# A change to a kernel

A Trainium2 kernel in raw Bass for eight cores. Each change is traced through the code before it is run; then its result is given, and at the end why.

## The inputs

From the reference program:

~~~python
kernel_name = 'mk_flamingo_gated_d1_seqx_r8_f29c62'
~~~

The reference program's inputs, by name, type and shape, before any split over the cores:

~~~text
x: float32 [16, 128, 128]
ctx_1024: float32 [16, 77, 128]
g_xattn: float32 [1]
g_ffn: float32 [1]
L0_xattn_Wq: float32 [128, 128]
L0_xattn_Wkv: float32 [128, 256]
L0_xattn_Wproj: float32 [128, 128]
L0_xattn_q_gamma: float32 [8]
L0_xattn_k_gamma: float32 [8]
L0_ffn_Wg: float32 [128, 8]
L0_ffn_bg: float32 [8]
L0_ffn_W1: float32 [8, 128, 512]
L0_ffn_b1: float32 [8, 512]
L0_ffn_W3: float32 [8, 128, 512]
L0_ffn_b3: float32 [8, 512]
L0_ffn_W2: float32 [8, 512, 128]
L0_ffn_b2: float32 [8, 128]
~~~

## The kernel

This version passes the check below. Parts that the changes do not touch are left out, as marked.

~~~python
import numpy as np
import concourse.bass as bass
from concourse import mybir
from concourse.alu_op_type import AluOpType as ALU
from contextlib import ExitStack
CORES = 8
BATCHES = 16
NB = BATCHES // CORES
P = 128
D = 128
T = NB * P
HEADS = 16
HD = D // HEADS
KEYS = 77
KP = KEYS + 1
FF = 512
EXPERTS = 8
FB = FF // P
UNITS = EXPERTS * FB
EW = 3 * FF
SLOT = 32
ROWG = P // SLOT
BLK = HEADS // ROWG
VPITCH = SLOT + HD
NK = NB * KEYS
LN_EPS, RMS_EPS, TOP_EPS = 1e-5, 1e-6, 1e-6
PAIRS = UNITS // 2
EP = FB // 2
LAG = 3
FFB = 4
NCH = 3
A_COLS = dict(wkv=2 * D, ctxT=NB * KP, wq=D, xT=T)
B_COLS = dict(gq=HD, gk=HD, bg=EXPERTS, iota=EXPERTS, wg=EXPERTS, b1=UNITS, b3=UNITS, b2=D,
              wp=D)
def places(cols):
    at, start = {}, 0
    for name, width in cols.items():
        at[name] = slice(start, start + width)
        start += width
    return at, start
A_AT, A_W = places(A_COLS)
B_AT, B_W = places(B_COLS)
XT_AT, WP_AT = A_AT["xT"].start, B_AT["wp"].start
PLAIN = (0, EXPERTS - 1)
SPLIT = EXPERTS - len(PLAIN)
POOL_FIRST = [(2, 1), (2, 2), (3, 0), (3, 1)]
POOL_LO = {2: [(4, 0)], 3: [(4, 1), (3, 2)], 4: [(5, 0)], 5: [(5, 1)], 6: [(6, 0)], 7: [(6, 1), (4, 2)], 8: [(5, 2)], 9: [(6, 2)]}
HB, LEAD = 4, 2
WARM = dict(on=5, sq=5, xn=4)
HOLD = dict(start=(2 * P,) * 3, norm=(4 * P, 4 * P, 2 * P))
FIRST_STEPS, STEPS = 6, 3
LOADS = [(1, 0), (1, 1), (0, 0), (0, 1), (0, 2), (1, 2)] + [(e, k) for e in range(2, EXPERTS) for k in range(NCH)]
AHEAD = 3
HELD = 6
ADDED = (6, 7, 9, 11, 13, 15)
def piece(k):
    return slice(k * FF, (k + 1) * FF)
def build(nc, in_a, in_b, in_g, in_w, c_rows, out):
    f32, f32r, u32 = mybir.dt.float32, mybir.dt.float32r, mybir.dt.uint32
    ACT, AX = mybir.ActivationFunctionType, mybir.AxisListType
    with ExitStack() as stack:
        def sb(name, shape, dt=f32):
            return stack.enter_context(nc.sbuf_tensor(name, shape, dt))
        def sem(name):
            return stack.enter_context(nc.semaphore(name))
# ... lines 66 to 69 left out
        bg, wg = (b_sb[:, B_AT[n]] for n in ("bg", "wg"))
# ... lines 71 to 75 left out
        w_raw = sb("w_raw", [P, EXPERTS, EW])
        w_hi, w_lo = sb("w_hi", [P, SPLIT, EW], f32r), sb("w_lo", [P, SPLIT, EW], f32r)
# ... lines 78 to 82 left out
        of_head, of_row, of_dim = sb("of_head", [P, HEADS]), sb("of_row", [P, BLK]), sb("of_dim", [P, HD])
# ... lines 84 to 87 left out
        ksq, kln, ky, kt, kg, kn = (sb(n, [P, NK]) for n in ("ksq", "kln", "ky", "kt", "kg", "kn"))
        early = sb("early", [P, 3, NB, P])
        xsq, qsq, qln = (early[:, i, :, :] for i in range(3))
        qy, qt, qg, qS = (sb(n, [P, NB, P]) for n in ("qy", "qt", "qg", "qS"))
        kbd = sb("kbd", [P, NB, BLK, KEYS])
        m_t, mS = sb("m_t", [P, NB, P]), sb("mS", [P, NB, P], f32r)
        va, ones = sb("va", [KEYS, NB, ROWG, BLK * VPITCH]), sb("ones", [KEYS, BLK * VPITCH])
        wide = sb("wide", [P, NB * ROWG, BLK * P])
        probs = wide[0:KEYS, :, :].rearrange("p (b r) t -> p b r t", b=NB)
        rden, oT = sb("rden", [P, NB, P]), sb("oT", [P, NB, P])
        wpg, wpc, wsum, wmean = sb("wpg", [P, D]), sb("wpc", [P, D]), sb("wsum", [P, 1]), sb("wmean", [P, 1])
        csq, xn = sb("csq", [P, NB, D + 1]), sb("xn", [P, NB, D])
        eps_root, neg_half = sb("eps_root", [P, 1]), sb("neg_half", [P, 1])
        csum, rx = sb("csum", [P, NB]), sb("rx", [P, NB])
        x2 = sb("x2", [P, NB, P])
        x2h, x2l = sb("x2h", [P, T], f32r), sb("x2l", [P, T], f32r)
        lg, ex, pr = (sb(n, [P, NB, EXPERTS]) for n in ("lg", "ex", "pr"))
        r4, s4 = sb("r4", [P, NB]), sb("s4", [P, NB])
        top, topi, topf = sb("top", [P, NB, 8]), sb("topi", [P, NB, 8], u32), sb("topf", [P, NB, 2])
        e12, cw = sb("e12", [P, NB, 2, EXPERTS]), sb("cw", [P, NB, EXPERTS])
        cT = sb("cT", [EXPERTS, T])
        cbc, hf = wide[:, 0:EXPERTS // 2, :].rearrange("p g (k t) -> p (g k) t", k=2), wide[:, EXPERTS // 2:EXPERTS // 2 + FFB, :]
        hh, hl = sb("hh", [P, HB, 2 * T], f32r), sb("hl", [P, HB, 2 * T], f32r)
        yt, acc = early[:, 0:2, :, :].rearrange("p e b t -> p e (b t)"), early[:, 2, :, :].rearrange("p b t -> p (b t)")
        bank = [stack.enter_context(nc.psum_tensor(f"bank{i}", [P, 512], f32)) for i in range(8)]
        cm_ps, xc_ps, q_ps, k_ps = bank[0][:, 0:D], bank[7][:, 0:T], [bank[1][:, 0:P], bank[2][:, 0:P]], bank[3][:, 0:NK]
        msq_ps, msk_ps, v_ps = [bank[4][:, 0:P], bank[5][:, 0:P]], bank[6][:, 0:NK], bank[0][0:KEYS, 0:T]
        max_ps = [[bank[3], bank[6], bank[4], bank[7]], [bank[5], bank[3], bank[6], bank[5]]]
        mT_ps = [bank[0][:, 0:P], bank[2][:, 0:P]]
        score = [[bank[1], bank[2], bank[4], bank[7]], [bank[5], bank[3], bank[6], bank[0]]]
        o_ps = [bank[1][:, 0:P], bank[4][:, 0:P]]
        den_ps = [bank[1][:, P:2 * P], bank[5][:, 0:P]]
        c_eps, c_ps = [bank[7][:, 0:D + 1], bank[2][:, 0:D + 1]], [bank[7][:, 0:D], bank[2][:, 0:D]]
        x2T_ps = [bank[6][:, 0:P], bank[7][:, 0:P]]
        lg_ps = bank[2][:, 0:NB * EXPERTS]
        cT_ps, acc_ps = bank[6][0:EXPERTS, T:2 * T], bank[3][:, 0:T]
# ... lines 124 to 126 left out
        y_ps = [bank[6 + e % 2][:, 0:T] for e in range(EXPERTS)]
        a_in, xT_in, b_in, wp_in, g_in, out_done = (
            sem(n) for n in ("a_in", "xT_in", "b_in", "wp_in", "g_in", "out_done"))
        w_in = [[sem(f"w_in{e}_{k}") for k in range(NCH)] for e in range(EXPERTS)]
        hi_done = [sem(f"hi_done{e}") for e in range(EXPERTS)]
        lo_done = [sem(f"lo_done{e}") for e in range(EXPERTS)]
        low_done = sem("low_done")
        init, one_done, id_done, half_done, mt_init, pool_init, center_done, head_done, row_done, pick_done, tanh_done = (
            sem(n) for n in ("init", "one_done", "id_done", "half_done", "mt_init", "pool_init", "center_done", "head_done", "row_done", "pick_done",
                             "tanh_done"))
        dve_step = sem("dve_step")
        cm_full, wc_done, k_full, xc_full, q_full, v_full = (
            sem(n) for n in ("cm_full", "wc_done", "k_full", "xc_full", "q_full", "v_full"))
        ksq_done, xsq_done, qsq_done, v_done = (sem(n) for n in ("ksq_done", "xsq_done", "qsq_done", "v_done"))
        msk_full, msq_full = sem("msk_full"), sem("msq_full")
        kln_done, ky_done, kt_done, kg_done, ku_done, kn_done, kbd_done = (
            sem(n) for n in ("kln_done", "ky_done", "kt_done", "kg_done", "ku_done", "kn_done", "kbd_done"))
        kbd1_done = sem("kbd1_done")
        qln_done, qy_done, qt_done, qg_done, qu_done, qS_done = (
            sem(n) for n in ("qln_done", "qy_done", "qt_done", "qg_done", "qu_done", "qS_done"))
        max_full, max_done = [sem(f"max_full{b}") for b in range(NB)], [sem(f"max_done{b}") for b in range(NB)]
        mT_full = sem("mT_full")
        mS_done, mS1_done = sem("mS_done"), sem("mS1_done")
        score_full, probs_done = sem("score_full"), sem("probs_done")
        den_full, o_full, rden_done, oT_done = (sem(n) for n in ("den_full", "o_full", "rden_done", "oT_done"))
        wpg_done, wpc_done = sem("wpg_done"), sem("wpc_done")
        c_full, csum_done, rx_done, xn_done, x2T_full, x2_done = (
            sem(n) for n in ("c_full", "csum_done", "rx_done", "xn_done", "x2T_full", "x2_done"))
        x2h_done, x2l_done, lg_full, lg_done, ex_done, route_step = (
            sem(n) for n in ("x2h_done", "x2l_done", "lg_full", "lg_done", "ex_done", "route_step"))
# ... lines 157 to 162 left out
        ROUTED = 12
        block = stack.enter_context(nc.Block())
        def nth(b, j):
            return b * ROWG + j
        def rows(r):
            return slice(SLOT * r, SLOT * (r + 1))
        def half(h):
            return slice(2 * SLOT * h, 2 * SLOT * (h + 1))
        def cols(i):
            return slice(P * i, P * (i + 1))
        def on_vector(t):
            return EP <= t < PAIRS - EP and t % 2 == 1
        def by_unit(t):
            return t < EP + LEAD
        def before(t):
            return t - 3 if t in (3, 4) else t - 2
        @block.sync
        def _(sp):
            sp.dma_start(a_sb[:, 0:XT_AT], in_a[:, 0:XT_AT]).then_inc(a_in, 16)
            sp.dma_start(a_sb[:, XT_AT:A_W], in_a[:, XT_AT:A_W]).then_inc(xT_in, 16)
            sp.dma_start(b_sb[:, :], in_b[:, 0:WP_AT]).then_inc(b_in, 16)
            for i in range(BLK):
                sp.dma_start(wp_sb[rows(i), :], in_b[:, WP_AT:B_W].rearrange("(r i d) c -> i r d c", r=ROWG, i=BLK)[i]
                             ).then_inc(wp_in, 16)
            for n, (e, k) in enumerate(LOADS):
                if n == HELD:
                    sp.wait_ge(probs_done, 1)
                if n >= AHEAD:
                    ahead_e, ahead_k = LOADS[n - AHEAD]
                    sp.wait_ge(w_in[ahead_e][ahead_k], 16)
                sp.dma_start(w_raw[:, e, piece(k)], in_w[e, :, piece(k)]).then_inc(w_in[e][k], 16)
            sp.wait_ge(cT_done, 1)
            sp.dma_start(c_rows, cT[:, :]).then_inc(rows_out, 16)
            sp.wait_ge(rows_out, 16)
            for e in range(EXPERTS):
                if e:
                    sp.wait_ge(c_in[e - 1], 16)
                sp.dma_start(cbc[:, e, :], c_rows[e:e + 1, :].to_broadcast([P, T])).then_inc(c_in[e], 16)
            sp.wait_ge(out_ready, NB)
            sp.dma_start(out, acc[:, :]).then_inc(out_done, 16)
            sp.wait_ge(out_done, 16)
        @block.gpsimd
        def _(pool):
            def split_lo(e, k):
                pool.wait_ge(hi_done[e], k + 1)
                s = piece(k)
                nc.gpsimd.tensor_tensor(w_lo[:, e - 1, s], w_raw[:, e, s], w_hi[:, e - 1, s].bitcast(f32),
                                        ALU.subtract).then_inc(lo_done[e], 1)
            nc.gpsimd.memset(ident, 1.0).then_inc(one_done, 1)
            pool.wait_ge(one_done, 1)
            nc.gpsimd.affine_select(ident, ident, [[-1, P]], ALU.is_equal, 0.0, base=0, channel_multiplier=1).then_inc(id_done, 1)
            nc.gpsimd.memset(neg_half[:, :], -0.5).then_inc(half_done, 1)
            nc.gpsimd.memset(m_t[:, :, :], 0.0).then_inc(mt_init, 1)
            nc.gpsimd.memset(va[:, :, :, :], 0.0).then_inc(pool_init, 1)
            nc.gpsimd.memset(ones[:, :], 0.0).then_inc(pool_init, 1)
            pool.wait_ge(pool_init, 2)
            nc.gpsimd.memset(ones[:, :].rearrange("p (i s) -> p i s", i=BLK)[:, :, 0:HD], 1.0).then_inc(pool_init, 1)
            pool.wait_ge(ky_done, 1)
            nc.gpsimd.tensor_tensor(kt[:, :], ky[:, :], ky[:, :], ALU.mult).then_inc(kt_done, 1)
            for b in range(NB):
                pool.wait_ge(qy_done, b + 1)
                nc.gpsimd.tensor_tensor(qt[:, b, :], qy[:, b, :], qy[:, b, :], ALU.mult).then_inc(qt_done, 1)
            pool.wait_ge(kbd_done, 1)
            nc.gpsimd.tensor_tensor(kbd[:, 1, :, :], kn[:, KEYS:NK].unsqueeze(1).to_broadcast([P, BLK, KEYS]),
                                    of_row[:, :].unsqueeze(2).to_broadcast([P, BLK, KEYS]), ALU.mult).then_inc(kbd1_done, 1)
            split_lo(2, 0)
            pool.wait_ge(half_done, 1)
            for b in range(NB):
                pool.wait_ge(csum_done, b + 1)
                nc.gpsimd.tensor_tensor(rx[:, b:b + 1], csum[:, b:b + 1], neg_half[:, :], ALU.pow).then_inc(rx_done, 1)
            pool.wait_ge(x2l_done, NB)
            for e, k in POOL_FIRST:
                split_lo(e, k)
            for t in range(EP, PAIRS - EP):
                if not on_vector(t):
                    if t >= HB + EP:
                        pool.wait_ge(down_done, t - HB + 1)
                    units = 1 if by_unit(t) else 2
                    for k in range(0, 2, units):
                        pool.wait_ge(hh_done, 2 * (t - EP) + k + units)
                        s = slice(k * T, (k + units) * T)
                        nc.gpsimd.tensor_tensor(hl[:, t % HB, s], hf[:, t % FFB, s], hh[:, t % HB, s].bitcast(f32),
                                                ALU.subtract).then_inc(hl_done, units)
                for e, k in POOL_LO.get(t, []):
                    split_lo(e, k)
        @block.scalar
        def _(act):
            act.dma_start(gates[:, :], in_g).then_inc(g_in, 16)
            nc.scalar.preload_act_table_set("exp_and_others")
            act.wait_ge(g_in, 16)
            nc.scalar.activation(gates[:, :], gates[:, :], ACT.Tanh).then_inc(tanh_done, 1)
            nc.scalar.preload_act_table_set("natural_log_exp_and_others")
            def split_hi(e, k):
                act.wait_ge(w_in[e][k], 16)
                s = piece(k)
                nc.scalar.copy(w_hi[:, e - 1, s], w_raw[:, e, s]).then_inc(hi_done[e], 1)
# ... lines 259 to 262 left out
            for b in range(NB):
                act.wait_ge(q_full, b + 1)
                nc.scalar.activation(qsq[:, b, :], q_ps[b], ACT.Square).then_inc(qsq_done, 1)
            act.wait_ge(init, 3)
            act.wait_ge(msk_full, 1)
            nc.scalar.activation(kln[:, :], msk_ps, ACT.Ln, bias=bias_k[:, 0:1]).then_inc(kln_done, 1)
            act.wait_ge(msq_full, 1)
            nc.scalar.activation(qln[:, 0, :], msq_ps[0], ACT.Ln, bias=bias_q[:, 0:1]).then_inc(qln_done, 1)
            act.wait_ge(kln_done, 1)
            nc.scalar.activation(ky[:, :], kln[:, :], ACT.Exp, scale=-0.5).then_inc(ky_done, 1)
            act.wait_ge(qln_done, 1)
            nc.scalar.activation(qy[:, 0, :], qln[:, 0, :], ACT.Exp, scale=-0.5).then_inc(qy_done, 1)
            act.wait_ge(msq_full, 2)
            nc.scalar.activation(qln[:, 1, :], msq_ps[1], ACT.Ln, bias=bias_q[:, 0:1]).then_inc(qln_done, 1)
            act.wait_ge(qln_done, 2)
            nc.scalar.activation(qy[:, 1, :], qln[:, 1, :], ACT.Exp, scale=-0.5).then_inc(qy_done, 1)
            act.wait_ge(pool_init, 1)
            act.wait_ge(v_full, 1)
            for b in range(NB):
                nc.scalar.copy(va[:, b, :, :].rearrange("p i (r s) -> p r i s", r=ROWG)[:, :, :, 0:HD],
                               v_ps[:, cols(b)].rearrange("p (r i d) -> p r i d", r=ROWG, i=BLK)).then_inc(v_done, 1)
            act.wait_ge(b_in, 16)
            def prob(b, r):
                act.wait_ge(score_full, nth(b, r) + 1)
                nc.scalar.activation(probs[:, b, r, :], score[b][r][0:KEYS, :], ACT.Exp).then_inc(probs_done, 1)
            def max_rows(h):
                act.wait_ge(mT_full, h + 1)
                nc.scalar.copy(mS[half(h), 0, :], mT_ps[0][half(h), :]).then_inc(mS_done, 1)
            max_rows(0)
            prob(0, 0)
            max_rows(1)
            for r in range(1, ROWG):
                prob(0, r)
            for r in range(ROWG):
                prob(1, r)
            def square(b):
                act.wait_ge(c_full, b + 1)
                nc.scalar.activation(csq[:, b, :], c_eps[b], ACT.Square, accum_out=csum[:, b:b + 1]).then_inc(csum_done, 1)
            def x2_high(b):
                act.wait_ge(x2_done, b + 1)
                nc.scalar.copy(x2h[:, cols(b)], x2[:, b, :]).then_inc(x2h_done, 1)
            split_hi(2, 0)
            split_hi(2, 1)
            square(0)
            split_hi(2, 2)
            square(1)
            split_hi(3, 0)
            x2_high(0)
            x2_high(1)
            split_hi(3, 1)
            split_hi(3, 2)
            act.wait_ge(lg_done, 1)
            nc.scalar.activation(ex[:, :, :], lg[:, :, :], ACT.Exp).then_inc(ex_done, 1)
            nc.scalar.preload_act_table_set("silu_and_others")
            def silu(t):
                act.wait_ge(up_full, t + 1)
                if FFB <= t < FFB + EP:
                    act.wait_ge(down_done, t - FFB + 1)
                elif t >= FFB:
                    if on_vector(t - FFB):
                        act.wait_ge(h_done, 2 * (t - FFB) + 2)
                    else:
                        act.wait_ge(hl_done, t - FFB - EP + 2)
                for k in range(2):
                    nc.scalar.activation(hf[:, t % FFB, k * T:(k + 1) * T], up[t][:, k * T:(k + 1) * T], ACT.Silu,
                                         bias=b1[:, 2 * t + k:2 * t + k + 1]).then_inc(silu_done, 1)
            def high(t):
                if t >= HB + EP:
                    act.wait_ge(down_done, t - HB + 1)
                units = 1 if by_unit(t) and not on_vector(t) else 2
                for k in range(0, 2, units):
                    act.wait_ge(h_done, 2 * t + k + units)
                    s = slice(k * T, (k + units) * T)
                    nc.scalar.copy(hh[:, t % HB, s], gate[t][:, s] if on_vector(t) else hf[:, t % FFB, s]
                                   ).then_inc(hh_done, units)
# ... lines 338 to 348 left out
        def _(dve):
            ve = nc.vector
            steps = [0]
            def link(ins):
                steps[0] += 1
                ins.then_inc(dve_step, 1)
                dve.wait_ge(dve_step, steps[0])
            def hold():
                return ve.memset(pad[:, :], 0.0)
# ... lines 358 to 389 left out
            def scale_q(b):
                dve.wait_ge(qy_done, b + 1)
                ve.scalar_tensor_tensor(out=qg[:, b, :], in0=q_ps[b], scalar=-0.5, in1=qy[:, b, :],
                                        op0=ALU.mult, op1=ALU.mult).then_inc(qg_done, 1)
            def refine_q(b):
                dve.wait_ge(qt_done, b + 1)
                ve.scalar_tensor_tensor(out=msq_ps[b], in0=msq_ps[b], scalar=RMS_EPS * LN_EPS, in1=qt[:, b, :],
                                        op0=ALU.add, op1=ALU.mult).then_inc(qu_done, 1)
            def finish_q(b):
                dve.wait_ge(qg_done, b + 1)
                dve.wait_ge(qu_done, b + 1)
                ve.scalar_tensor_tensor(out=qS[:, b, :], in0=msq_ps[b], scalar=-3.0, in1=qg[:, b, :],
                                        op0=ALU.add, op1=ALU.mult).then_inc(qS_done, 1)
# ... lines 403 to 412 left out
            ve.scalar_tensor_tensor(out=kn[:, :], in0=msk_ps, scalar=-3.0, in1=kg[:, :],
                                    op0=ALU.add, op1=ALU.mult).then_inc(kn_done, 1)
            finish_q(0)
            dve.wait_ge(kn_done, 1)
            ve.tensor_tensor(kbd[:, 0, :, :], kn[:, 0:KEYS].unsqueeze(1).to_broadcast([P, BLK, KEYS]),
                             of_row[:, :].unsqueeze(2).to_broadcast([P, BLK, KEYS]), ALU.mult).then_inc(kbd_done, 1)
            scale_q(1)
            refine_q(1)
            finish_q(1)
            dve.wait_ge(mt_init, 1)
            def largest(b, r):
                dve.wait_ge(max_full[b], r + 1)
                ve.tensor_reduce(m_t[:, b, SLOT * r:SLOT * r + BLK],
                                 max_ps[b][r][:, 0:BLK * KEYS].rearrange("p (i t) -> p i t", i=BLK),
                                 AX.X, ALU.max, negate=True).then_inc(max_done[b], 1)
            largest(0, 0)
            largest(0, 1)
            largest(1, 0)
            largest(0, 2)
            largest(0, 3)
            for r in range(1, ROWG):
                largest(1, r)
            dve.wait_ge(mT_full, 3)
            ve.tensor_copy(mS[:, 1, :], mT_ps[1]).then_inc(mS1_done, 1)
            def divide(b):
                dve.wait_ge(den_full, b + 1)
                if b == 0:
                    dve.wait_ge(o_full, 1)
                ve.reciprocal(rden[:, b, :], den_ps[b]).then_inc(rden_done, 1)
                dve.wait_ge(rden_done, b + 1)
                dve.wait_ge(o_full, b + 1)
                ve.tensor_tensor(oT[:, b, :], o_ps[b], rden[:, b, :], ALU.mult).then_inc(oT_done, 1)
            def hi(e):
                for k in range(NCH):
                    dve.wait_ge(w_in[e][k], 16)
                    ve.tensor_copy(w_hi[:, e - 1, piece(k)], w_raw[:, e, piece(k)]).then_inc(hi_done[e], 1)
            hi(1)
            for k in range(NCH):
                dve.wait_ge(hi_done[1], k + 1)
                ve.tensor_tensor(w_lo[:, 0, piece(k)], w_raw[:, 1, piece(k)], w_hi[:, 0, piece(k)].bitcast(f32),
                                 ALU.subtract).then_inc(lo_done[1], 1)
            divide(0)
            divide(1)
            def normed(b):
                dve.wait_ge(rx_done, b + 1)
                ve.tensor_scalar(xn[:, b, :], c_ps[b], rx[:, b:b + 1], float(D) ** 0.5, ALU.mult, ALU.mult).then_inc(xn_done, 1)
            def x2_copy(b):
                dve.wait_ge(x2T_full, b + 1)
                ve.tensor_copy(x2[:, b, :], x2T_ps[b]).then_inc(x2_done, 1)
            def x2_low(b):
                dve.wait_ge(x2h_done, b + 1)
                ve.tensor_tensor(x2l[:, cols(b)], x2T_ps[b], x2h[:, cols(b)].bitcast(f32),
                                 ALU.subtract).then_inc(x2l_done, 1)
            normed(0)
            x2_copy(0)
            normed(1)
            x2_copy(1)
            x2_low(0)
            x2_low(1)
            dve.wait_ge(lg_full, NB)
            link(ve.tensor_tensor(lg[:, :, :], lg_ps.rearrange("p (b e) -> p b e", b=NB),
                                  bg.unsqueeze(1).to_broadcast([P, NB, EXPERTS]), ALU.add))
            link(ve.tensor_reduce(r4[:, :], lg[:, :, :], AX.X, ALU.max))
            ve.tensor_tensor(lg[:, :, :], lg[:, :, :], r4[:, :].unsqueeze(2).to_broadcast([P, NB, EXPERTS]),
                             ALU.subtract).then_inc(lg_done, 1)
            routed = [0]
            def route(ins):
                routed[0] += 1
                ins.then_inc(route_step, 1)
            def wide(ap, n):
                return ap.unsqueeze(2).to_broadcast([P, NB, n])
            def each_batch(op):
                hold()
                for b in range(NB):
                    ins = op(b)
                return ins
            def after_exp():
                dve.wait_ge(ex_done, 1)
                return ve.tensor_reduce(s4[:, :], ex[:, :, :], AX.X, ALU.add)
            pairs = [P, NB, 2, EXPERTS]
# ... lines 493 to 511 left out
            def router_steps(n):
                for _ in range(min(n, len(router))):
                    if routed[0]:
                        dve.wait_ge(route_step, routed[0])
                    route(router.pop(0)())
            def hidden(t):
                dve.wait_ge(gate_full, t + 1)
                for k in range(2):
                    dve.wait_ge(silu_done, 2 * t + k + 1)
                    s = slice(k * T, (k + 1) * T)
                    ve.scalar_tensor_tensor(out=gate[t][:, s] if on_vector(t) else hf[:, t % FFB, s], in0=gate[t][:, s],
                                            scalar=b3[:, 2 * t + k:2 * t + k + 1], in1=hf[:, t % FFB, s],
                                            op0=ALU.add, op1=ALU.mult).then_inc(h_done, 1)
                router_steps(STEPS)
            def low(t):
                dve.wait_ge(hh_done, 2 * (t - EP) + 2)
                if t >= HB + EP:
                    dve.wait_ge(down_done, t - HB + 1)
                ve.tensor_tensor(hl[:, t % HB, :], gate[t][:, :], hh[:, t % HB, :].bitcast(f32),
                                 ALU.subtract).then_inc(low_done, 1)
            def weigh_last():
                dve.wait_ge(down_done, PAIRS)
                dve.wait_ge(acc_done, EXPERTS - 2)
                dve.wait_ge(c_in[EXPERTS - 1], 16)
                last, halves = (EXPERTS - 1) % 2, [cols(b) for b in range(NB)]
                for s in halves:
                    ve.tensor_tensor(yt[:, last, s], y_ps[-1][:, s], cbc[:, EXPERTS - 1, s],
                                     ALU.mult).then_inc(y_read, 1)
                dve.wait_ge(acc_done, EXPERTS - 1)
                for b, s in enumerate(halves):
                    dve.wait_ge(y_read, EXPERTS + b)
                    ve.tensor_tensor(acc[:, s], acc[:, s], yt[:, last, s], ALU.add).then_inc(out_ready, 1)
            def weigh(e):
                dve.wait_ge(down_done, EP * (e + 1))
                dve.wait_ge(c_in[e], 16)
                if e >= 2:
                    dve.wait_ge(acc_done, e - 1)
                ve.tensor_tensor(yt[:, e % 2, :], y_ps[e], cbc[:, e, :],
                                 ALU.mult).then_inc(y_read, 1)
            def add(e):
                dve.wait_ge(y_read, e + 1)
                if e == 0:
                    dve.wait_ge(base_full, 1)
                else:
                    dve.wait_ge(acc_done, e)
                ve.tensor_tensor(acc_ps if e < EXPERTS - 2 else acc[:, :], acc_ps, yt[:, e % 2, :],
                                 ALU.add).then_inc(acc_done, 1)
            router_steps(FIRST_STEPS)
            for t in range(PAIRS):
                hidden(t)
                if on_vector(t - 1):
                    low(t - 1)
                if t in ADDED:
                    weigh(ADDED.index(t))
# ... lines 566 to 570 left out
        def _(pe):
            def three(dst, a_hi, a_lo, b_hi, b_lo, start=True, stop=True):
                nc.tensor.matmul(dst, a_hi, b_hi, start=start, stop=False)
                nc.tensor.matmul(dst, a_lo, b_hi, start=False, stop=False)
                return nc.tensor.matmul(dst, a_hi, b_lo, start=False, stop=stop)
            def mm(dst, a, b, start=True, stop=True, **more):
                return nc.tensor.matmul(dst, a, b, start=start, stop=stop, **more)
            def warm(n, into):
                for _ in range(n):
                    nc.tensor.matmul(into[:, 0:2 * P], filler[:, 0:P], filler[:, 0:2 * P], start=True, stop=True)
            def hold(widths, into):
                for w in widths:
                    mm(into[:, 0:w], filler[:, 0:P].bitcast(f32), filler[:, 0:w].bitcast(f32))
# ... lines 584 to 595 left out
            pe.wait_ge(ksq_done, 1)
            mm(msk_ps, head_w[:, :], ksq[:, :]).then_inc(msk_full, 1)
            pe.wait_ge(xsq_done, 1)
            for b in range(NB):
                mm(msq_ps[b], eps_w[:, :], xsq[:, b, :], stop=False)
                pe.wait_ge(qsq_done, b + 1)
                mm(msq_ps[b], head_w[:, :], qsq[:, b, :], start=False).then_inc(msq_full, 1)
            for b in range(NB):
                ins = mm(v_ps[:, cols(b)], ctxT[:, b, :], wkv[:, D:2 * D])
            ins.then_inc(v_full, 1)
            hold(HOLD["norm"], bank[7])
            def largest(b, r):
                mm(max_ps[b][r][:, 0:BLK * KEYS], qS[rows(r), b, :],
                   kbd[rows(r), b, :, :].rearrange("p i t -> p (i t)")).then_inc(max_full[b], 1)
            def turn_half(h):
                seen = slice(0, 2 * SLOT * (h + 1))
                nc.tensor.transpose(mT_ps[0][seen, :], m_t[:, 0, seen], ident).then_inc(mT_full, 1)
            def scores(b, groups):
                for i in range(BLK):
                    for r in groups:
                        mm(score[b][r][0:KEYS, cols(i)], kbd[rows(r), b, i, :], qS[rows(r), b, :],
                           start=(i == 0), stop=False, skip_group_check=True)
            def less_max(b, groups):
                for i in range(BLK):
                    for r in groups:
                        ins = mm(score[b][r][0:KEYS, cols(i)],
                                 pick[rows(r), i:i + 1].to_broadcast([SLOT, KEYS]), mS[rows(r), b, :],
                                 start=False, stop=True, skip_group_check=True)
                        if i == BLK - 1:
                            ins.then_inc(score_full, 1)
            def weighted(b, r):
                for i in range(BLK):
                    ins = mm(o_ps[b][rows(i), :], va[:, b, i, rows(r)], probs[:, b, r, cols(i)],
                             start=(r == 0), stop=(r == ROWG - 1), skip_group_check=True)
                if r == ROWG - 1:
                    ins.then_inc(o_full, 1)
            def summed(b, r):
                for i in range(BLK):
                    ins = mm(den_ps[b][rows(i), :], ones[:, rows(r)], probs[:, b, r, cols(i)],
                             start=(r == 0 and b == 1), stop=(r == ROWG - 1), skip_group_check=True)
                if r == ROWG - 1:
                    ins.then_inc(den_full, 1)
            def centered(b):
                mm(c_ps[b], xT[:, cols(b)], center[:, :], stop=False, skip_group_check=True)
                mm(c_eps[b][:, D:D + 1], mean_w[:, :], eps_root[:, :], start=False, skip_group_check=True)
            def attended(b):
                pe.wait_ge(oT_done, b + 1)
                pe.wait_ge(wpc_done, 1)
                mm(c_ps[b], oT[:, b, :], wpc[:, :], start=False, skip_group_check=True).then_inc(c_full, 1)
            def turn_x2(b):
                pe.wait_ge(xn_done, b + 1)
                nc.tensor.transpose(x2T_ps[b], xn[:, b, :], ident).then_inc(x2T_full, 1)
            def logits(b):
                pe.wait_ge(x2_done, b + 1)
                mm(lg_ps[:, b * EXPERTS:(b + 1) * EXPERTS], x2[:, b, :], wg).then_inc(lg_full, 1)
            pe.wait_ge(kbd_done, 1)
            pe.wait_ge(qS_done, 1)
            for r in range(ROWG):
                largest(0, r)
            pe.wait_ge(kbd1_done, 1)
            pe.wait_ge(qS_done, 2)
            largest(1, 0)
            scores(0, (0, 1))
            pe.wait_ge(v_done, NB)
            pe.wait_ge(max_done[0], 2)
            turn_half(0)
            pe.wait_ge(max_done[1], 1)
            for r in range(1, ROWG):
                largest(1, r)
            pe.wait_ge(pick_done, 1)
            pe.wait_ge(mS_done, 1)
            less_max(0, (0, 1))
            pe.wait_ge(max_done[0], ROWG)
            turn_half(1)
            scores(0, (2, 3))
            pe.wait_ge(mS_done, 2)
            less_max(0, (2, 3))
            pe.wait_ge(pool_init, 3)
            pe.wait_ge(probs_done, 1)
            weighted(0, 0)
            summed(0, 0)
            pe.wait_ge(probs_done, 2)
            pe.wait_ge(max_done[1], ROWG)
            nc.tensor.transpose(mT_ps[1], m_t[:, 1, :], ident).then_inc(mT_full, 1)
            scores(1, range(ROWG))
            pe.wait_ge(mS1_done, 1)
            less_max(1, range(ROWG))
            for r in range(1, ROWG):
                pe.wait_ge(probs_done, r + 1)
                weighted(0, r)
                summed(0, r)
            for r in range(ROWG):
                pe.wait_ge(probs_done, nth(1, r) + 1)
                summed(1, r)
                weighted(1, r)
# ... lines 691 to 702 left out
            def first_pair(t, b):
                for k in range(2):
                    pe.wait_ge(w_in[0][k], 16)
                pe.wait_ge(x2_done, b + 1)
                for m, (dst, full) in enumerate(((up[t], up_full), (gate[t], gate_full))):
                    for k in range(2):
                        c = m * FF + (2 * t + k) * P
                        ins = mm(dst[:, k * T + b * P:k * T + (b + 1) * P], w_raw[:, 0, c:c + P], x2[:, b, :])
                    if b == NB - 1:
                        ins.then_inc(full, 1)
            first_pair(0, 0)
            turn_x2(1)
            first_pair(1, 0)
            logits(0)
            first_pair(0, 1)
            logits(1)
            first_pair(1, 1)
            def up_gate(t):
                e = t // EP
                if t == PAIRS - EP:
                    for k in range(2):
                        pe.wait_ge(w_in[e][k], 16)
                if t == EP:
                    pe.wait_ge(x2h_done, NB)
                    pe.wait_ge(x2l_done, NB)
                    pe.wait_ge(lg_done, 1)
                if t % EP == 0 and e not in PLAIN:
                    pe.wait_ge(hi_done[e], 2)
                    pe.wait_ge(lo_done[e], 2)
                for m, (dst, full) in enumerate(((up[t], up_full), (gate[t], gate_full))):
                    if m == 0 and t > 2:
                        pe.wait_ge(silu_done, 2 * before(t) + 2)
                    elif m == 1 and on_vector(t - 3):
                        pe.wait_ge(low_done, (t - 3 - EP) // 2 + 1)
                    elif m == 1 and t > 2:
                        pe.wait_ge(h_done, 2 * (t - 3) + 2)
                    for k in range(2):
                        c = m * FF + (2 * (t % EP) + k) * P
                        if e in PLAIN:
                            ins = mm(dst[:, k * T:(k + 1) * T], w_raw[:, e, c:c + P],
                                     x2[:, :, :].rearrange("p b t -> p (b t)"))
                        else:
                            ins = three(dst[:, k * T:(k + 1) * T], w_hi[:, e - 1, c:c + P], w_lo[:, e - 1, c:c + P],
                                        x2h[:, :], x2l[:, :])
                    ins.then_inc(full, 1)
            def down(t):
                e = t // EP
                if t % EP == 0 and e in PLAIN:
                    pe.wait_ge(w_in[e][2], 16)
                elif t % EP == 0:
                    pe.wait_ge(hi_done[e], NCH)
                    pe.wait_ge(lo_done[e], NCH)
                if t % EP == 0 and e >= 2:
                    pe.wait_ge(y_read, e - 1)
                for k in range(2):
                    f = 2 * (t % EP) + k
                    c, s = 2 * FF + f * P, slice(k * T, (k + 1) * T)
# ... lines 760 to 763 left out
                    if on_vector(t):
                        pe.wait_ge(low_done, (t - EP) // 2 + 1)
                    else:
                        pe.wait_ge(hl_done, t - EP + (k + 1 if by_unit(t) else 2))
                    ins = three(y_ps[e], w_hi[:, e - 1, c:c + P], w_lo[:, e - 1, c:c + P],
                                hh[:, t % HB, s], hl[:, t % HB, s], start=(f == 0), stop=(f == FB - 1))
# ... lines 770 to 784 left out
_PROGRAM = {}
def program():
    if "nc" not in _PROGRAM:
        nc = bass.Bass("TRN2", target_bir_lowering=False)
        f32 = mybir.dt.float32
        shapes = {"in_a": (P, A_W), "in_b": (P, B_W), "in_g": (P, 2), "in_w": (EXPERTS, P, EW)}
        args = [nc.dram_tensor(n, s, f32, kind="ExternalInput").ap() for n, s in shapes.items()]
        c_rows = nc.dram_tensor("c_rows", (EXPERTS, T), f32, kind="Internal").ap()
        out = nc.dram_tensor("out_T", (D, T), f32, kind="ExternalOutput").ap()
        build(nc, *args, c_rows, out)
        _PROGRAM["nc"] = nc
    return _PROGRAM["nc"]
# ... lines 797 to 800 left out
    def rows(a, n=P):
        return np.repeat(np.asarray(a).reshape(1, -1), n, axis=0)
    def tall(a):
        a = np.asarray(a)
        return np.concatenate([a, np.zeros((P - a.shape[0], a.shape[1]), np.float32)], axis=0)
    def blocks(a):
        return np.asarray(a).reshape(UNITS, P).T
    def turned(a):
        return a.transpose(2, 0, 1).reshape(D, -1)
# ... lines 810 to 831 left out
~~~

## The check

Each version is built for the chip and then run in the instruction-level simulator with its race detector on. The run must end, and the outputs must be finite and agree with the reference within bounds. A version can fail by a data race, a semaphore race, a deadlock, NaN or inf, wrong values, a read of memory that it has not written, or a refusal by the build. The simulator fills memory that was never written with NaN and refuses most reads of bytes that still belong to an earlier tile.

## Change 1, to the kernel above

~~~diff
--- before.py
+++ after.py
@@ -1,3 +1,4 @@
+import math
 import numpy as np
 import concourse.bass as bass
 from concourse import mybir
@@ -43,15 +44,14 @@
 XT_AT, WP_AT = A_AT["xT"].start, B_AT["wp"].start
 PLAIN = (0, EXPERTS - 1)
 SPLIT = EXPERTS - len(PLAIN)
-POOL_FIRST = [(2, 1), (2, 2), (3, 0), (3, 1)]
+POOL_FIRST = [(2, 2), (3, 0), (3, 1)]
 POOL_LO = {2: [(4, 0)], 3: [(4, 1), (3, 2)], 4: [(5, 0)], 5: [(5, 1)], 6: [(6, 0)], 7: [(6, 1), (4, 2)], 8: [(5, 2)], 9: [(6, 2)]}
 HB, LEAD = 4, 2
 WARM = dict(on=5, sq=5, xn=4)
 HOLD = dict(start=(2 * P,) * 3, norm=(4 * P, 4 * P, 2 * P))
-FIRST_STEPS, STEPS = 6, 3
+STEPS = 3
 LOADS = [(1, 0), (1, 1), (0, 0), (0, 1), (0, 2), (1, 2)] + [(e, k) for e in range(2, EXPERTS) for k in range(NCH)]
 AHEAD = 3
-HELD = 6
 ADDED = (6, 7, 9, 11, 13, 15)
 def piece(k):
     return slice(k * FF, (k + 1) * FF)
@@ -97,7 +97,7 @@
         rden, oT = sb("rden", [P, NB, P]), sb("oT", [P, NB, P])
         wpg, wpc, wsum, wmean = sb("wpg", [P, D]), sb("wpc", [P, D]), sb("wsum", [P, 1]), sb("wmean", [P, 1])
         csq, xn = sb("csq", [P, NB, D + 1]), sb("xn", [P, NB, D])
-        eps_root, neg_half = sb("eps_root", [P, 1]), sb("neg_half", [P, 1])
+        eps_root, neg_half, euler = sb("eps_root", [P, 1]), sb("neg_half", [P, 1]), sb("euler", [P, NB * EXPERTS])
         csum, rx = sb("csum", [P, NB]), sb("rx", [P, NB])
         x2 = sb("x2", [P, NB, P])
         x2h, x2l = sb("x2h", [P, T], f32r), sb("x2l", [P, T], f32r)
@@ -108,11 +108,12 @@
         cT = sb("cT", [EXPERTS, T])
         cbc, hf = wide[:, 0:EXPERTS // 2, :].rearrange("p g (k t) -> p (g k) t", k=2), wide[:, EXPERTS // 2:EXPERTS // 2 + FFB, :]
         hh, hl = sb("hh", [P, HB, 2 * T], f32r), sb("hl", [P, HB, 2 * T], f32r)
+        q_blk = sb("q_blk", [P, NB, BLK, P])
         yt, acc = early[:, 0:2, :, :].rearrange("p e b t -> p e (b t)"), early[:, 2, :, :].rearrange("p b t -> p (b t)")
         bank = [stack.enter_context(nc.psum_tensor(f"bank{i}", [P, 512], f32)) for i in range(8)]
         cm_ps, xc_ps, q_ps, k_ps = bank[0][:, 0:D], bank[7][:, 0:T], [bank[1][:, 0:P], bank[2][:, 0:P]], bank[3][:, 0:NK]
         msq_ps, msk_ps, v_ps = [bank[4][:, 0:P], bank[5][:, 0:P]], bank[6][:, 0:NK], bank[0][0:KEYS, 0:T]
-        max_ps = [[bank[3], bank[6], bank[4], bank[7]], [bank[5], bank[3], bank[6], bank[5]]]
+        max_ps = [[bank[3], bank[6], bank[4], bank[7]], [bank[5], bank[3], bank[6], bank[0]]]
         mT_ps = [bank[0][:, 0:P], bank[2][:, 0:P]]
         score = [[bank[1], bank[2], bank[4], bank[7]], [bank[5], bank[3], bank[6], bank[0]]]
         o_ps = [bank[1][:, 0:P], bank[4][:, 0:P]]
@@ -130,9 +131,9 @@
         w_in = [[sem(f"w_in{e}_{k}") for k in range(NCH)] for e in range(EXPERTS)]
         hi_done = [sem(f"hi_done{e}") for e in range(EXPERTS)]
         lo_done = [sem(f"lo_done{e}") for e in range(EXPERTS)]
-        low_done = sem("low_done")
-        init, one_done, id_done, half_done, mt_init, pool_init, center_done, head_done, row_done, pick_done, tanh_done = (
-            sem(n) for n in ("init", "one_done", "id_done", "half_done", "mt_init", "pool_init", "center_done", "head_done", "row_done", "pick_done",
+        low_done, hi1_done = sem("low_done"), sem("hi1_done")
+        init, one_done, id_done, half_done, euler_done, mt_init, pool_init, center_done, head_done, row_done, pick_done, tanh_done = (
+            sem(n) for n in ("init", "one_done", "id_done", "half_done", "euler_done", "mt_init", "pool_init", "center_done", "head_done", "row_done", "pick_done",
                              "tanh_done"))
         dve_step = sem("dve_step")
         cm_full, wc_done, k_full, xc_full, q_full, v_full = (
@@ -141,7 +142,7 @@
         msk_full, msq_full = sem("msk_full"), sem("msq_full")
         kln_done, ky_done, kt_done, kg_done, ku_done, kn_done, kbd_done = (
             sem(n) for n in ("kln_done", "ky_done", "kt_done", "kg_done", "ku_done", "kn_done", "kbd_done"))
-        kbd1_done = sem("kbd1_done")
+        kbd1_done, qb_done = sem("kbd1_done"), [sem(f"qb_done{b}") for b in range(NB)]
         qln_done, qy_done, qt_done, qg_done, qu_done, qS_done = (
             sem(n) for n in ("qln_done", "qy_done", "qt_done", "qg_done", "qu_done", "qS_done"))
         max_full, max_done = [sem(f"max_full{b}") for b in range(NB)], [sem(f"max_done{b}") for b in range(NB)]
@@ -185,8 +186,6 @@
                 sp.dma_start(wp_sb[rows(i), :], in_b[:, WP_AT:B_W].rearrange("(r i d) c -> i r d c", r=ROWG, i=BLK)[i]
                              ).then_inc(wp_in, 16)
             for n, (e, k) in enumerate(LOADS):
-                if n == HELD:
-                    sp.wait_ge(probs_done, 1)
                 if n >= AHEAD:
                     ahead_e, ahead_k = LOADS[n - AHEAD]
                     sp.wait_ge(w_in[ahead_e][ahead_k], 16)
@@ -204,7 +203,10 @@
         @block.gpsimd
         def _(pool):
             def split_lo(e, k):
-                pool.wait_ge(hi_done[e], k + 1)
+                if e == 1 and k > 0:
+                    pool.wait_ge(hi1_done, k)
+                else:
+                    pool.wait_ge(hi_done[e], k + 1)
                 s = piece(k)
                 nc.gpsimd.tensor_tensor(w_lo[:, e - 1, s], w_raw[:, e, s], w_hi[:, e - 1, s].bitcast(f32),
                                         ALU.subtract).then_inc(lo_done[e], 1)
@@ -212,6 +214,7 @@
             pool.wait_ge(one_done, 1)
             nc.gpsimd.affine_select(ident, ident, [[-1, P]], ALU.is_equal, 0.0, base=0, channel_multiplier=1).then_inc(id_done, 1)
             nc.gpsimd.memset(neg_half[:, :], -0.5).then_inc(half_done, 1)
+            nc.gpsimd.memset(euler[:, :], math.e).then_inc(euler_done, 1)
             nc.gpsimd.memset(m_t[:, :, :], 0.0).then_inc(mt_init, 1)
             nc.gpsimd.memset(va[:, :, :, :], 0.0).then_inc(pool_init, 1)
             nc.gpsimd.memset(ones[:, :], 0.0).then_inc(pool_init, 1)
@@ -225,12 +228,18 @@
             pool.wait_ge(kbd_done, 1)
             nc.gpsimd.tensor_tensor(kbd[:, 1, :, :], kn[:, KEYS:NK].unsqueeze(1).to_broadcast([P, BLK, KEYS]),
                                     of_row[:, :].unsqueeze(2).to_broadcast([P, BLK, KEYS]), ALU.mult).then_inc(kbd1_done, 1)
-            split_lo(2, 0)
+            for k in range(NCH):
+                split_lo(1, k)
             pool.wait_ge(half_done, 1)
             for b in range(NB):
                 pool.wait_ge(csum_done, b + 1)
                 nc.gpsimd.tensor_tensor(rx[:, b:b + 1], csum[:, b:b + 1], neg_half[:, :], ALU.pow).then_inc(rx_done, 1)
-            pool.wait_ge(x2l_done, NB)
+            for k in range(2):
+                split_lo(2, k)
+            pool.wait_ge(euler_done, 1)
+            pool.wait_ge(lg_done, 1)
+            nc.gpsimd.tensor_tensor(ex[:, :, :].rearrange("p b e -> p (b e)"), euler[:, :],
+                                    lg[:, :, :].rearrange("p b e -> p (b e)"), ALU.pow).then_inc(ex_done, 1)
             for e, k in POOL_FIRST:
                 split_lo(e, k)
             for t in range(EP, PAIRS - EP):
@@ -281,13 +290,20 @@
             for b in range(NB):
                 nc.scalar.copy(va[:, b, :, :].rearrange("p i (r s) -> p r i s", r=ROWG)[:, :, :, 0:HD],
                                v_ps[:, cols(b)].rearrange("p (r i d) -> p r i d", r=ROWG, i=BLK)).then_inc(v_done, 1)
-            act.wait_ge(b_in, 16)
+            act.wait_ge(row_done, 1)
+            def spread(b):
+                act.wait_ge(qS_done, b + 1)
+                for i in range(BLK):
+                    nc.scalar.activation(q_blk[:, b, i, :], qS[:, b, :], ACT.Copy, scale=of_row[:, i:i + 1]).then_inc(qb_done[b], 1)
             def prob(b, r):
                 act.wait_ge(score_full, nth(b, r) + 1)
                 nc.scalar.activation(probs[:, b, r, :], score[b][r][0:KEYS, :], ACT.Exp).then_inc(probs_done, 1)
             def max_rows(h):
                 act.wait_ge(mT_full, h + 1)
                 nc.scalar.copy(mS[half(h), 0, :], mT_ps[0][half(h), :]).then_inc(mS_done, 1)
+            spread(0)
+            split_hi(1, 0)
+            spread(1)
             max_rows(0)
             prob(0, 0)
             max_rows(1)
@@ -295,25 +311,23 @@
                 prob(0, r)
             for r in range(ROWG):
                 prob(1, r)
+            nc.scalar.preload_act_table_set("silu_and_others")
             def square(b):
                 act.wait_ge(c_full, b + 1)
                 nc.scalar.activation(csq[:, b, :], c_eps[b], ACT.Square, accum_out=csum[:, b:b + 1]).then_inc(csum_done, 1)
             def x2_high(b):
                 act.wait_ge(x2_done, b + 1)
                 nc.scalar.copy(x2h[:, cols(b)], x2[:, b, :]).then_inc(x2h_done, 1)
+            square(0)
             split_hi(2, 0)
+            square(1)
             split_hi(2, 1)
-            square(0)
+            x2_high(0)
             split_hi(2, 2)
-            square(1)
-            split_hi(3, 0)
-            x2_high(0)
             x2_high(1)
-            split_hi(3, 1)
-            split_hi(3, 2)
-            act.wait_ge(lg_done, 1)
-            nc.scalar.activation(ex[:, :, :], lg[:, :, :], ACT.Exp).then_inc(ex_done, 1)
-            nc.scalar.preload_act_table_set("silu_and_others")
+            for k in range(NCH):
+                split_hi(3, k)
+            act.wait_ge(b_in, 16)
             def silu(t):
                 act.wait_ge(up_full, t + 1)
                 if FFB <= t < FFB + EP:
@@ -425,13 +439,9 @@
                 ve.tensor_reduce(m_t[:, b, SLOT * r:SLOT * r + BLK],
                                  max_ps[b][r][:, 0:BLK * KEYS].rearrange("p (i t) -> p i t", i=BLK),
                                  AX.X, ALU.max, negate=True).then_inc(max_done[b], 1)
-            largest(0, 0)
-            largest(0, 1)
-            largest(1, 0)
-            largest(0, 2)
-            largest(0, 3)
-            for r in range(1, ROWG):
-                largest(1, r)
+            for b in range(NB):
+                for r in range(ROWG):
+                    largest(b, r)
             dve.wait_ge(mT_full, 3)
             ve.tensor_copy(mS[:, 1, :], mT_ps[1]).then_inc(mS1_done, 1)
             def divide(b):
@@ -442,15 +452,9 @@
                 dve.wait_ge(rden_done, b + 1)
                 dve.wait_ge(o_full, b + 1)
                 ve.tensor_tensor(oT[:, b, :], o_ps[b], rden[:, b, :], ALU.mult).then_inc(oT_done, 1)
-            def hi(e):
-                for k in range(NCH):
-                    dve.wait_ge(w_in[e][k], 16)
-                    ve.tensor_copy(w_hi[:, e - 1, piece(k)], w_raw[:, e, piece(k)]).then_inc(hi_done[e], 1)
-            hi(1)
-            for k in range(NCH):
-                dve.wait_ge(hi_done[1], k + 1)
-                ve.tensor_tensor(w_lo[:, 0, piece(k)], w_raw[:, 1, piece(k)], w_hi[:, 0, piece(k)].bitcast(f32),
-                                 ALU.subtract).then_inc(lo_done[1], 1)
+            for k in range(1, NCH):
+                dve.wait_ge(w_in[1][k], 16)
+                ve.tensor_copy(w_hi[:, 0, piece(k)], w_raw[:, 1, piece(k)]).then_inc(hi1_done, 1)
             divide(0)
             divide(1)
             def normed(b):
@@ -470,10 +474,10 @@
             x2_low(0)
             x2_low(1)
             dve.wait_ge(lg_full, NB)
-            link(ve.tensor_tensor(lg[:, :, :], lg_ps.rearrange("p (b e) -> p b e", b=NB),
-                                  bg.unsqueeze(1).to_broadcast([P, NB, EXPERTS]), ALU.add))
-            link(ve.tensor_reduce(r4[:, :], lg[:, :, :], AX.X, ALU.max))
-            ve.tensor_tensor(lg[:, :, :], lg[:, :, :], r4[:, :].unsqueeze(2).to_broadcast([P, NB, EXPERTS]),
+            in_bank = lg_ps.rearrange("p (b e) -> p b e", b=NB)
+            link(ve.tensor_tensor(in_bank, in_bank, bg.unsqueeze(1).to_broadcast([P, NB, EXPERTS]), ALU.add))
+            link(ve.tensor_reduce(r4[:, :], in_bank, AX.X, ALU.max))
+            ve.tensor_tensor(lg[:, :, :], in_bank, r4[:, :].unsqueeze(2).to_broadcast([P, NB, EXPERTS]),
                              ALU.subtract).then_inc(lg_done, 1)
             routed = [0]
             def route(ins):
@@ -556,7 +560,6 @@
                     dve.wait_ge(acc_done, e)
                 ve.tensor_tensor(acc_ps if e < EXPERTS - 2 else acc[:, :], acc_ps, yt[:, e % 2, :],
                                  ALU.add).then_inc(acc_done, 1)
-            router_steps(FIRST_STEPS)
             for t in range(PAIRS):
                 hidden(t)
                 if on_vector(t - 1):
@@ -611,10 +614,11 @@
                 seen = slice(0, 2 * SLOT * (h + 1))
                 nc.tensor.transpose(mT_ps[0][seen, :], m_t[:, 0, seen], ident).then_inc(mT_full, 1)
             def scores(b, groups):
-                for i in range(BLK):
-                    for r in groups:
-                        mm(score[b][r][0:KEYS, cols(i)], kbd[rows(r), b, i, :], qS[rows(r), b, :],
-                           start=(i == 0), stop=False, skip_group_check=True)
+                pe.wait_ge(qb_done[b], BLK)
+                for r in groups:
+                    mm(score[b][r][0:KEYS, :], kn[rows(r), b * KEYS:(b + 1) * KEYS],
+                       q_blk[rows(r), b, :, :].rearrange("p i t -> p (i t)"),
+                       stop=False, skip_group_check=True)
             def less_max(b, groups):
                 for i in range(BLK):
                     for r in groups:
@@ -652,15 +656,13 @@
             pe.wait_ge(qS_done, 1)
             for r in range(ROWG):
                 largest(0, r)
-            pe.wait_ge(kbd1_done, 1)
-            pe.wait_ge(qS_done, 2)
-            largest(1, 0)
             scores(0, (0, 1))
             pe.wait_ge(v_done, NB)
             pe.wait_ge(max_done[0], 2)
             turn_half(0)
-            pe.wait_ge(max_done[1], 1)
-            for r in range(1, ROWG):
+            pe.wait_ge(kbd1_done, 1)
+            pe.wait_ge(qS_done, 2)
+            for r in range(ROWG - 1):
                 largest(1, r)
             pe.wait_ge(pick_done, 1)
             pe.wait_ge(mS_done, 1)
@@ -669,6 +671,7 @@
             turn_half(1)
             scores(0, (2, 3))
             pe.wait_ge(mS_done, 2)
+            largest(1, ROWG - 1)
             less_max(0, (2, 3))
             pe.wait_ge(pool_init, 3)
             pe.wait_ge(probs_done, 1)
@@ -714,8 +717,9 @@
             turn_x2(1)
             first_pair(1, 0)
             logits(0)
+            pe.wait_ge(x2_done, NB)
+            logits(1)
             first_pair(0, 1)
-            logits(1)
             first_pair(1, 1)
             def up_gate(t):
                 e = t // EP
@@ -727,7 +731,9 @@
                     pe.wait_ge(x2l_done, NB)
                     pe.wait_ge(lg_done, 1)
                 if t % EP == 0 and e not in PLAIN:
-                    pe.wait_ge(hi_done[e], 2)
+                    pe.wait_ge(hi_done[e], 1 if e == 1 else 2)
+                    if e == 1:
+                        pe.wait_ge(hi1_done, 1)
                     pe.wait_ge(lo_done[e], 2)
                 for m, (dst, full) in enumerate(((up[t], up_full), (gate[t], gate_full))):
                     if m == 0 and t > 2:
@@ -750,7 +756,10 @@
                 if t % EP == 0 and e in PLAIN:
                     pe.wait_ge(w_in[e][2], 16)
                 elif t % EP == 0:
-                    pe.wait_ge(hi_done[e], NCH)
+                    if e == 1:
+                        pe.wait_ge(hi1_done, NCH - 1)
+                    else:
+                        pe.wait_ge(hi_done[e], NCH)
                     pe.wait_ge(lo_done[e], NCH)
                 if t % EP == 0 and e >= 2:
                     pe.wait_ge(y_read, e - 1)
~~~

### Trace

1. The diff, hunk by hunk.
- Constants: `POOL_FIRST` loses (2, 1); `FIRST_STEPS` and `HELD` go.
- Buffers: `euler` [P, 16] and `q_blk` [P, 2, 4, 128], about 4.1 KiB per partition; `max_ps[1][3]` moves from bank 5 to bank 0.
- Semaphores: `hi1_done`, `euler_done` and `qb_done[b]` added.
- Sync: the `probs_done` hold on loads goes.
- Pool: `split_lo(1, k)` arrives, `euler` is filled, `ex` comes from a `pow`; the `x2l_done` wait goes.
- Scalar: `spread(b)` fills `q_blk`, `split_hi(1, 0)` is added, the order of squares and splits changes, and `Exp` on `ex` goes.
- Vector: `largest` runs in plain order, expert 1 has only pieces 1 and 2, logits are biased inside bank 2, and the first router burst goes.
- Tensor: `scores` becomes one matmul per group from `kn` and `q_blk`; `scores(0, (0, 1))` precedes `pe.wait_ge(qS_done, 2)`; `largest(1, 3)` moves; `logits(1)` precedes `first_pair(0, 1)`; expert 1 waits use `hi1_done`.

2. Loads. Without `HELD`, load 6 waits only for load 3. Each load goes to its own `w_raw[:, e, piece(k)]` and own semaphore, and `w_raw` is a separate buffer. Nothing is overwritten.

3. Expert 1 split. ACT's `split_hi(1, 0)` raises `hi_done[1]` to 1; DVE raises `hi1_done` to 1 and 2 for pieces 1 and 2. Pool waits `hi_done[1] >= 1`, then `hi1_done >= 1`, `>= 2`. PE waits 1 plus `hi1_done` 1 for up and gate, then 2 for down. Each semaphore has one incrementing engine, so each wait has one meaning.

4. Operands of the new `scores`. `kn` is written by DVE and DVE waits `kn_done` before the kbd product; PE waits `kbd_done`. `q_blk` has four activations per b, and `qb_done[b]` must reach 4. `spread` reads `qS` after `qS_done >= b + 1` and `of_row` after `row_done`. The matmul is 4·128 = 512 fp32 columns, exactly one 2 KiB bank, which meets the Trainium skill's PSUM limit. Its default start clears that bank's `has_written` bits, not its data, on the quadrants it writes, and `less_max` accumulates onto its output with start False. This is legal.

5. The banks of the moved `scores(0, (0, 1))`. `score[0]` begins with bank 1 and bank 2. Those are `q_ps[0]` and `q_ps[1]`. Who still reads them? ACT's Square reads both, and `qsq_done` is waited by PE before the msq products, so ACT is finished. DVE's `scale_q(b)` has `in0=q_ps[b]`. For b = 0, its `qg_done` feeds `finish_q(0)`, whose `qS_done` 1 PE awaits; bank 1 is closed.

6. Bank 2 and `scale_q(1)`. The DVE stream is `finish_q(0)`, the `kbd[:, 0]` product with `kbd_done`, then `scale_q(1)`, `refine_q(1)`, `finish_q(1)`. The read of `q_ps[1]` thus comes after both increments that PE has awaited, `kbd_done` 1 and `qS_done` 1. PE then issues `largest(0, 0..3)` into banks 3, 6, 4, 7, and in `scores` waits only `qb_done[0] >= 4`.

7. Does `qb_done[0]` carry the missing order through ACT? `spread(0)` waits `qS_done >= 1`. ACT's earlier printed waits are `msq_full`, `kln_done`, `qln_done`, `pool_init`, `v_full` and `row_done`. `row_done` guards `of_row`, which DVE already uses in the kbd product before `scale_q(1)`. `scale_q(1)` announces itself only by `qg_done` 2, awaited by `finish_q(1)`, which gives `qS_done` 2. ACT asks for that in `spread(1)`, after `spread(0)`; PE asks for it after `scores(0, (0, 1))`. Before the change, PE's wait for 2 stood before these scores.

8. Could an unseen PE line supply it? `scale_q(1)` needs `qy_done` 2, hence `msq_full` 2, which PE posts in printed lines; everything from there to `scores` is printed: the v products, `hold(HOLD["norm"], bank[7])`, the waits and `largest`. No wait reaches `scale_q(1)`. So PE's write of `score[0][1]` in bank 2 and DVE's read of `q_ps[1]` are unordered. In likely time the four activations and four maxima let DVE finish first, but time is not an order. The Trainium skill's PSUM page asks that semaphores guard PSUM by bank and quadrant between two engines, and counts overlap as a collision.

9. Other banks of the score phase. `largest(1, 0)` into bank 5 follows `qS_done` 2, so `finish_q(1)` has left `msq_ps[1]`. `largest(1, 1)` and `(1, 2)` use banks 3 and 6, read by DVE's `largest(0, 0)` and `(0, 1)`; `max_done[0] >= 2` precedes. `largest(1, 3)` uses bank 0 after `mS_done` 2, so ACT has read both halves of `mT_ps[0]`. `score[1][3]` in bank 0 waits `max_done[1] >= 4`. These close.

10. Progress. DVE's `largest(1, 3)` needs `mS_done` 2, from ACT's `max_rows(1)`. That follows `prob(0, 0)`, whose `score_full` 1 comes from `less_max(0, (0, 1))`, issued earlier on PE. `max_done[0]` reaching 4 does not depend on `largest(1, 3)`. No cycle here.

11. Pool's reciprocal root waits on `csum_done`; both squares precede the second expert-2 split on ACT, and Pool takes expert 2 afterwards. The `pow` for `ex` waits `euler_done` and `lg_done` and touches SBUF only, as the Trainium skill requires of GpSimd. ACT no longer writes `ex`, leaving one writer.

12. Logits in bank 2. Each DVE operation has one PSUM input, with `bg` or `r4` in SBUF, and `link` orders the first two. `up_gate(2)` still waits `lg_done`. The `up` and `gate` banks, the router list and PE's cT turn are left out; `STEPS` alone gives 48 steps over 16 pairs, but where PE waits for `route_step` cannot be checked.

13. Weighing: the added engines' waits close except on bank 2. The unordered pair `scale_q(1)` against `scores(0, (0, 1))` exists on every schedule as a missing edge and is met early. The forecast is that the race detector reports this pair; the residual chance is that its judgement depends on the times actually simulated.

Verdict before the run: it fails with a data race (chance of passing: 17 in 100).

### Result

The version failed with a data race.

~~~text
PsumBankConflict: PSUM bank conflict (core 0): PE WRITE(bank2) and the earlier DVE READ(bank2) both use PSUM bank 2, partitions 0-31, and nothing orders them: the earlier instruction is DVE instruction #28 and engine PE is only synchronized with DVE instructions through #27.
Prior Instruction I-454 : DVE TensorScalarPtr out=[dt.float32@qg_set+128:[[256, 128], [1, 128]]] in=[dt.float32@bank2_set:[[512, 128], [1, 128]], -0.5, dt.float32@qy_set+128:[[256, 128], [1, 128]]] op0=AluOpType.mult reverse0=False op1=AluOpType.mult reverse1=False apply_transpose=False is_tensor_scalar_addr=False is_scalar_tensor_tensor=True is_tensor_tensor_scan=False negate_second_output=False  update:S[qg_done]++1
Current Instruction I-731 :  PE Matmult out=[dt.float32@bank2_set:[[512, 77], [1, 512]]] in=[dt.float32@q_blk_set+32768:[[1024, 32], [1, 512]], dt.float32@kn_set+4928:[[154, 32], [1, 77]]] start_tensor_calc=True stop_tensor_calc=False tile_size=(32, 128) tile_position=(32, 0) 
~~~

## Trying a fix

Steps 6 to 8 found it: DVE #28 is `scale_q(1)`, reading `q_ps[1]` in bank 2; PE's I-731 is group 1 of `scores(0, (0, 1))`. PE is synchronized through #27. A wait for `qg_done` 2 supplies that edge and keeps the early scores ahead of `qS_done` 2.

~~~diff
--- before.py
+++ after.py
@@ -657,4 +657,5 @@
             for r in range(ROWG):
                 largest(0, r)
+            pe.wait_ge(qg_done, 2)
             scores(0, (0, 1))
             pe.wait_ge(v_done, NB)
~~~

`qg_done` reaches 2 only when `scale_q(1)` completes, so every later PE write to bank 2 is ordered after that read. That instruction needs `qy_done` 2, which rests on matmuls PE issued earlier, so no cycle forms. The remaining risk is a second fault behind this one, in the left-out bank tables for `up` and `gate`, or where PE waits for the router after `FIRST_STEPS` went. Chance of passing: 85 in 100.

The patched version passed the check.

The run confirms that PE's wait for `qg_done` 2 before `scores(0, (0, 1))` is enough for the check; the patched version was not run on a chip. It cures the fault and keeps the new scores ahead of `qS_done` 2. It also holds group 0, whose bank 1 was already free; a wait between the two groups would keep that overlap, which no run tested. The forecast's risk about the `up` and `gate` banks and the router did not show.

## Why change 1 failed

The deciding rule comes from the Trainium skill's PSUM page: two engines that use one bank and quadrant need an order between them, whatever the operands of the later access wait for.

Before the change, `pe.wait_ge(qS_done, 2)` stood ahead of these scores, and `finish_q(1)`, which posts that count, itself waits `qg_done` 2. On a chip an overlap would raise `PSUM_COLLISION` and could give wrong data; whether timing makes them overlap is not run.

The trace in hindsight. The forecast was right, and steps 6 to 8 decided it.

The list of ACT's earlier printed waits in step 7 is incomplete: it leaves out `g_in`, `q_full`, `init` and `msk_full`. ACT passes all four before it posts `qy_done` 2, which `scale_q(1)` itself awaits, so none of them can order that read, and the step's conclusion stands.

Step 12 left the router and `route_step` open because their lines are left out; the patched version passed without a change there. The result settles the doubt of step 13 about simulated times: the report speaks of missing order.

To carry over. When matmuls are moved ahead of a wait, list every earlier tenant of each PSUM bank they write, and check that the order still in front covers the last read or write of that bank, in the quadrants they share, by each other engine, not just the producer of the operands.
